# A change to a kernel

A Trainium2 kernel in Tile. Each change is traced through the code before it is run; then its result is given, and at the end why.

## The inputs

From the reference program:

~~~python
kernel_name = 'mk_rec_standalone_d1_rec_9f20fc'
def setup_inputs(seed: int = 0):
    np.random.seed(seed)
    _w = jnp.asarray
    def _rec_inputs():
        import jax
        import jax.numpy as jnp
        _rk = jax.random.key(seed)
        r_sparse_embedding = -9.29491e-06 + 0.100016 * jax.random.normal(jax.random.fold_in(_rk, 1), (1024, 39, 64), jnp.float32)
        return r_sparse_embedding
    r_sparse_embedding = _rec_inputs()
    def _L0_rec_setup():
        import jax, jax.numpy as jnp
        import numpy as np
        B, F, E = (2048, 39, 64)
        HID = [64, 64, 64]
        def _cin_layer(Xk, X0, W, b):
            O = W.shape[0]
            Hk, Fdim = (Xk.shape[1], X0.shape[1])
            Wr = W.reshape(O, Hk, Fdim)
            return jnp.einsum('bhe,bfe,ohf->boe', Xk, X0, Wr) + b[None, :, None]
        key = jax.random.key(seed)
        ks = jax.random.split(key, 10)
        x = jax.random.normal(ks[0], (B, F, E), dtype=jnp.float32) * 0.1
        in0, in12 = (F * F, F * HID[0])
        W0 = jax.random.normal(ks[1], (HID[0], in0), dtype=jnp.float32) * 0.02
        b0 = jnp.zeros((HID[0],), dtype=jnp.float32)
        W1 = jax.random.normal(ks[2], (HID[1], in12), dtype=jnp.float32) * 0.02
        b1 = jnp.zeros((HID[1],), dtype=jnp.float32)
        W2 = jax.random.normal(ks[3], (HID[2], in12), dtype=jnp.float32) * 0.02
        b2 = jnp.zeros((HID[2],), dtype=jnp.float32)
        fc_w = jax.random.normal(ks[4], (1, sum(HID)), dtype=jnp.float32) * 0.05
        fc_b = jnp.zeros((1,), dtype=jnp.float32)
        return {'sparse_embedding': x, 'W0': W0, 'b0': b0, 'W1': W1, 'b1': b1, 'W2': W2, 'b2': b2, 'fc_w': fc_w, 'fc_b': fc_b}
    _L0_rec_all = _L0_rec_setup()
    _L0_rec_in = {k: v for k, v in _L0_rec_all.items() if k in ('W0', 'b0', 'W1', 'b1', 'W2', 'b2', 'fc_w', 'fc_b', )}
    del _L0_rec_all
    return {
        "r_sparse_embedding": r_sparse_embedding,
        "L0_rec_W0": _L0_rec_in["W0"],
        "L0_rec_b0": _L0_rec_in["b0"],
        "L0_rec_W1": _L0_rec_in["W1"],
        "L0_rec_b1": _L0_rec_in["b1"],
        "L0_rec_W2": _L0_rec_in["W2"],
        "L0_rec_b2": _L0_rec_in["b2"],
        "L0_rec_fc_w": _L0_rec_in["fc_w"],
        "L0_rec_fc_b": _L0_rec_in["fc_b"],
    }
~~~

## The kernel

This version passes the check below.

~~~python
from contextlib import ExitStack
import concourse.bass as bass
import concourse.tile as tile
from concourse import mybir
from concourse._compat import with_exitstack
F32 = mybir.dt.float32
AF = mybir.ActivationFunctionType
ALU = mybir.AluOpType
AX = mybir.AxisListType
B, F, E, H = 1024, 39, 64, 64
FH = F * H
NG = 3
K = NG * F
STEP = (0, 15, 9, 6)
BASE = (0, 3, 5, 20)
LAST = 11
PAIRS = ((0, 1), (0, 2), (1, 2), (0, 3), (1, 3), (2, 3))
NCHUNK = len(PAIRS) + 1
MM = 512
SUB = 1024
BLK = 2048
BB = BLK // E
SB = SUB // E
NBLK = B // BB
FW = 2 * F
FX = FW + 2
_dist = sorted(
    min(d % F, -d % F)
    for i, k in PAIRS
    for j in range(NG)
    for d in [(STEP[k] - STEP[i]) * j + BASE[k] - BASE[i]]
)
assert sorted(_dist + [LAST]) == list(range(1, F // 2 + 1))
assert max(2 * s + b for s, b in zip(STEP, BASE)) < F
def rows(t, first, steps, n):
    base = t[:]
    width = base.ap[-1][1] if len(base.ap) == 2 else n
    ap = [[s * width, k] for s, k in steps] + [[1, n]]
    return bass.AP(base.tensor, base.offset + first * width, ap)
@with_exitstack
def cin_kernel(ctx: ExitStack, tc: tile.TileContext, x, w0t, b0, w1, b1, w2, b2, fc_w, fc_b, out):
    nc = tc.nc
    PSUM = bass.MemoryType.PSUM
    DRAM = bass.MemoryType.DRAM
    const = ctx.enter_context(tc.tile_pool(name="const", bufs=1))
    dram = ctx.enter_context(tc.tile_pool(name="dram", bufs=1, space=DRAM))
    xds = ctx.enter_context(tc.tile_pool(name="xds", bufs=4, space=DRAM))
    stage = ctx.enter_context(tc.tile_pool(name="stage", bufs=3))
    rolls = ctx.enter_context(tc.tile_pool(name="rolls", bufs=2))
    prods = ctx.enter_context(tc.tile_pool(name="prods", bufs=4))
    work = ctx.enter_context(tc.tile_pool(name="work", bufs=2))
    psum = ctx.enter_context(tc.tile_pool(name="psum", bufs=4, space=PSUM))
    ctx.enter_context(tc.manual_schedule())
    q = []
    for i in range(2):
        qt = const.tile([K, BLK], F32, name=f"q{i}")
        nc.gpsimd.memset(qt, 1.0)
        q.append(qt)
    xv = x.rearrange("b f e -> f b e")
    xs, xd, r = {}, {}, {}
    def load(n):
        xs[n] = stage.tile([F, BLK], F32, name="xs", tag="xs")
        nc.sync.dma_start(
            xs[n].rearrange("p (b e) -> p b e", e=E), xv[:, n * BB : (n + 1) * BB, :]
        )
    def store(n):
        xd[n] = xds.tile([FW, BLK], F32, name="xd", tag="xd")
        nc.sync.dma_start(xd[n][0:F], xs[n])
        nc.sync.dma_start(xd[n][F:FW], xs[n])
    def roll(n):
        r[n] = [rolls.tile([K, BLK], F32, name=f"r{i}", tag=f"r{i}") for i in range(4)]
        for i in range(4):
            nc.sync.dma_start(r[n][i], rows(xd[n], BASE[i], [(1, F), (STEP[i], NG)], BLK))
        qt = q[n % 2]
        nc.sync.dma_start(qt[0:K:NG], xd[n][LAST : LAST + F])
        nc.sync.dma_start(qt[1:K:NG], xd[n][0:F])
    w2s = const.tile([H, FH], F32, name="w2s")
    nc.sync.dma_start(w2s, w2)
    fc = const.tile([H, 3], F32, name="fc")
    nc.scalar.dma_start(fc, fc_w.rearrange("o (l h) -> h (o l)", h=H))
    w1s = const.tile([H, FH], F32, name="w1s")
    nc.scalar.dma_start(w1s, w1)
    wide0 = dram.tile([FW * FW, H], F32, name="wide0")
    wide0v = wide0.rearrange("(b a) h -> b (a h)", a=FW)
    w0v = w0t.rearrange("b a h -> b (a h)")
    for i in range(2):
        for k in range(2):
            nc.gpsimd.dma_start(
                wide0v[i * F : (i + 1) * F, k * F * H : (k + 1) * F * H], w0v
            )
    bias = const.tile([H, 2], F32, name="bias")
    nc.scalar.dma_start(bias[:, 0:1], b1.rearrange("(h o) -> h o", o=1))
    nc.scalar.dma_start(bias[:, 1:2], b2.rearrange("(h o) -> h o", o=1))
    b0s = const.tile([128, 1], F32, name="b0s")
    nc.scalar.dma_start(b0s[H:128], b0.rearrange("(h o) -> h o", o=1))
    fcb = const.tile([1, 1], F32, name="fcb")
    nc.scalar.dma_start(fcb, fc_b.rearrange("(p o) -> p o", o=1))
    load(0)
    store(0)
    load(1)
    roll(0)
    wa = const.tile([K, NCHUNK, 2 * H], F32, name="wa")
    wb = const.tile([K, NCHUNK, 2 * H], F32, name="wb")
    nc.vector.memset(wa[:, NCHUNK - 1, :], 0.0)
    nc.vector.memset(wb[:, NCHUNK - 1, :], 0.0)
    wfin = const.tile([H + F, 1], F32, name="wfin")
    nc.vector.memset(wfin[0:H], 1.0)
    fc2 = const.tile([H, 32], F32, name="fc2")
    nc.vector.tensor_copy(fc2, fc[:, 2:3].to_broadcast([H, 32]))
    v2 = const.tile([H, FX], F32, name="v2")
    nc.vector.tensor_copy(v2[:, FW:FX], fc[:, 1:2].to_broadcast([H, 2]))
    n8 = 8 * F
    pv = psum.tile([128, 2, MM], F32, name="pv", tag="po")
    for half in range(2):
        for t in range(4):
            g = 4 * half + t
            nc.tensor.matmul(
                pv[32 * t : 32 * t + 32, half, 0:n8],
                fc2,
                w2s[:, g * n8 : (g + 1) * n8],
                start=True,
                stop=True,
            )
    vrow = const.tile([128, 2, n8], F32, name="vrow")
    for half in range(2):
        nc.vector.tensor_copy(vrow[:, half], pv[:, half, 0:n8])
        nc.scalar.dma_start(v2[32 * half : 32 * half + 32, 0:F], vrow[0:128:32, half])
    nc.vector.tensor_copy(v2[:, F:FW], v2[:, 0:F])
    w1v = w1s.rearrange("o (h f) -> o f h", f=F)
    wide = dram.tile([FX * FW, H], F32, name="wide")
    widev = wide.rearrange("(b a) h -> b (a h)", a=FW)
    for g in range(5):
        f0, f1 = 8 * g, min(8 * g + 8, F)
        n = (f1 - f0) * H
        pt = psum.tile([128, SUB], F32, name="pt", tag="po")
        nc.tensor.matmul(pt[0:FX, :n], v2, w1v[:, f0:f1, :], start=True, stop=True)
        part = const.tile([FX, MM], F32, name=f"part{g}")
        nc.vector.tensor_copy(part[:, :n], pt[0:FX, :n])
        for k in range(2):
            nc.scalar.dma_start(widev[:, (k * F + f0) * H : (k * F + f1) * H], part[:, :n])
    def gather(engine, dst, table, i, k, cols):
        first = BASE[k] * FW + BASE[i]
        steps = [(FW + 1, F), (STEP[k] * FW + STEP[i], NG)]
        engine.dma_start(dst[:, cols], rows(table, first, steps, H))
    def line(engine, dst, table, j, cols, first, step):
        engine.dma_start(dst[j:K:NG, NCHUNK - 1, cols], rows(table, first, [(step, F)], H))
    tcol, wcol = slice(0, H), slice(H, 2 * H)
    for c, (i, k) in enumerate(PAIRS):
        gather(nc.gpsimd, wa[:, c], wide0, i, k, wcol)
        gather(nc.gpsimd, wb[:, c], wide0, k, i, wcol)
    line(nc.gpsimd, wa, wide0, 0, wcol, LAST * FW, FW + 1)
    line(nc.gpsimd, wb, wide0, 0, wcol, LAST, FW + 1)
    line(nc.gpsimd, wa, wide0, 1, wcol, 0, FW + 1)
    for c, (i, k) in enumerate(PAIRS):
        gather(nc.scalar, wa[:, c], wide, i, k, tcol)
        gather(nc.sync, wb[:, c], wide, k, i, tcol)
    line(nc.scalar, wa, wide, 0, tcol, LAST * FW, FW + 1)
    line(nc.sync, wb, wide, 0, tcol, LAST, FW + 1)
    line(nc.scalar, wa, wide, 1, tcol, 0, FW + 1)
    line(nc.sync, wa, wide, 2, tcol, FW * FW, 1)
    store(1)
    pc = psum.tile([128, SUB], F32, name="pc", tag="po")
    nc.tensor.matmul(pc[0:F, 0:1], v2[:, 0:F], bias[:, 0:1], start=True, stop=True)
    nc.tensor.matmul(pc[0:1, MM : MM + 1], bias[:, 0:1], fc[:, 1:2], start=True, stop=False)
    nc.tensor.matmul(pc[0:1, MM : MM + 1], bias[:, 1:2], fc[:, 2:3], start=False, stop=True)
    nc.scalar.copy(wfin[H : H + F], pc[0:F, 0:1])
    kfin = const.tile([1, 1], F32, name="kfin")
    nc.scalar.activation(kfin, pc[0:1, MM : MM + 1], AF.Identity, bias=fcb, scale=float(E))
    sums = const.tile([H + F, B], F32, name="sums")
    po, g = {}, {}
    def product(n, c):
        a, b = (r[n][PAIRS[c][0]], r[n][PAIRS[c][1]]) if c < len(PAIRS) else (r[n][0], q[n % 2])
        p = prods.tile([K, BLK], F32, name="p", tag="p")
        nc.vector.tensor_tensor(p, a, b, ALU.mult)
        return p
    def multiply(n, c, p):
        if c == 0:
            po[n] = [psum.tile([128, SUB], F32, name="po", tag="po") for _ in range(BLK // SUB)]
        for m in range(BLK // MM):
            nc.tensor.matmul(
                po[n][m // 2][:, bass.ts(m % 2, MM)],
                wa[:, c, :],
                p[:, bass.ts(m, MM)],
                start=(c == 0),
                stop=(c == NCHUNK - 1),
            )
    def fields(n):
        g[n] = []
        for h in range(BLK // SUB):
            gt = work.tile([H + F, SUB], F32, name="g", tag="g")
            nc.scalar.copy(gt[H : H + F], xs[n][:, bass.ts(h, SUB)])
            g[n].append(gt)
    def finish(n):
        x1 = []
        for h in range(BLK // SUB):
            t = work.tile([H, SUB], F32, name="x1", tag="x1")
            nc.scalar.activation(t, po[n][h][H:128, :], AF.Identity, bias=b0s[H:128])
            x1.append(t)
        for h in range(BLK // SUB):
            gt = g[n][h]
            nc.vector.scalar_tensor_tensor(
                gt[0:H], po[n][h][0:H, :], fc[:, 0:1], x1[h], ALU.add, ALU.mult
            )
            b_at = n * BB + h * SB
            nc.vector.tensor_reduce(
                sums[:, b_at : b_at + SB], gt.rearrange("p (b e) -> p b e", e=E), AX.X, ALU.add
            )
    for n in range(NBLK):
        if n + 1 < NBLK:
            roll(n + 1)
        if n + 2 < NBLK:
            load(n + 2)
            store(n + 2)
        for c in range(NCHUNK):
            p = product(n, c)
            if n == 0:
                nc.vector.tensor_tensor(wa[:, c], wa[:, c], wb[:, c], ALU.add)
            multiply(n, c, p)
            if n > 0 and c == 3:
                finish(n - 1)
        fields(n)
    finish(NBLK - 1)
    y = const.tile([1, B], F32, name="y")
    for m in range(B // MM):
        py = psum.tile([128, SUB], F32, name="py", tag="po")
        nc.tensor.matmul(py[0:1, 0:MM], wfin, sums[:, bass.ts(m, MM)], start=True, stop=True)
        nc.scalar.activation(y[:, bass.ts(m, MM)], py[0:1, 0:MM], AF.Identity, bias=kfin)
    nc.sync.dma_start(out.rearrange("b o -> o b"), y)
def kernel(
    r_sparse_embedding,
    L0_rec_W0,
    L0_rec_b0,
    L0_rec_W1,
    L0_rec_b1,
    L0_rec_W2,
    L0_rec_b2,
    L0_rec_fc_w,
    L0_rec_fc_b,
):
    import numpy as np
    import concourse.bacc as bacc
    from concourse.bass_utils import run_bass_kernel_spmd
    ins = {
        "x": r_sparse_embedding,
        "w0t": np.asarray(L0_rec_W0).reshape(H, F, F).transpose(2, 1, 0),
        "b0": L0_rec_b0,
        "w1": L0_rec_W1,
        "b1": L0_rec_b1,
        "w2": L0_rec_W2,
        "b2": L0_rec_b2,
        "fc_w": L0_rec_fc_w,
        "fc_b": L0_rec_fc_b,
    }
    nc = bacc.Bacc("TRN2", target_bir_lowering=False, num_devices=1)
    arrays, args = {}, []
    for name, a in ins.items():
        a = np.ascontiguousarray(a)
        arrays[f"in_{name}"] = a
        args.append(
            nc.dram_tensor(f"in_{name}", a.shape, mybir.dt.from_np(a.dtype), kind="ExternalInput").ap()
        )
    args.append(nc.dram_tensor("out_y", (B, 1), F32, kind="ExternalOutput").ap())
    with tile.TileContext(nc) as tc:
        cin_kernel(tc, *args)
    r = run_bass_kernel_spmd(nc, [arrays], core_ids=[0])
    return r.results[0]["out_y"]
~~~

## The check

Each version is built for the chip and then run in the instruction-level simulator with its race detector on. The run must end, and the outputs must be finite and agree with the reference within bounds. A version can fail by a data race, a semaphore race, a deadlock, NaN or inf, wrong values, a read of memory that it has not written, or a refusal by the build. The simulator fills memory that was never written with NaN and refuses most reads of bytes that still belong to an earlier tile. Tile gives a tile its slot at its first write; tiles of one tag take their slots in the order in which the code first writes them, while other ready work may be reordered; a deadlock over slots is found when the kernel is built.

## Change 1, to the kernel above

~~~diff
--- before.py
+++ after.py
@@ -44,23 +44,17 @@
     DRAM = bass.MemoryType.DRAM
     const = ctx.enter_context(tc.tile_pool(name="const", bufs=1))
     dram = ctx.enter_context(tc.tile_pool(name="dram", bufs=1, space=DRAM))
-    xds = ctx.enter_context(tc.tile_pool(name="xds", bufs=4, space=DRAM))
-    stage = ctx.enter_context(tc.tile_pool(name="stage", bufs=3))
+    xds = ctx.enter_context(tc.tile_pool(name="xds", bufs=5, space=DRAM))
+    stage = ctx.enter_context(tc.tile_pool(name="stage", bufs=4))
     rolls = ctx.enter_context(tc.tile_pool(name="rolls", bufs=2))
     prods = ctx.enter_context(tc.tile_pool(name="prods", bufs=4))
-    work = ctx.enter_context(tc.tile_pool(name="work", bufs=2))
     psum = ctx.enter_context(tc.tile_pool(name="psum", bufs=4, space=PSUM))
     ctx.enter_context(tc.manual_schedule())
-    q = []
-    for i in range(2):
-        qt = const.tile([K, BLK], F32, name=f"q{i}")
-        nc.gpsimd.memset(qt, 1.0)
-        q.append(qt)
     xv = x.rearrange("b f e -> f b e")
     xs, xd, r = {}, {}, {}
-    def load(n):
+    def load(n, engine):
         xs[n] = stage.tile([F, BLK], F32, name="xs", tag="xs")
-        nc.sync.dma_start(
+        engine.dma_start(
             xs[n].rearrange("p (b e) -> p b e", e=E), xv[:, n * BB : (n + 1) * BB, :]
         )
     def store(n):
@@ -74,98 +68,99 @@
         qt = q[n % 2]
         nc.sync.dma_start(qt[0:K:NG], xd[n][LAST : LAST + F])
         nc.sync.dma_start(qt[1:K:NG], xd[n][0:F])
-    w2s = const.tile([H, FH], F32, name="w2s")
-    nc.sync.dma_start(w2s, w2)
+    wa = const.tile([K, NCHUNK, 2 * H], F32, name="wa")
+    wb = const.tile([K, NCHUNK, 2 * H], F32, name="wb")
     fc = const.tile([H, 3], F32, name="fc")
-    nc.scalar.dma_start(fc, fc_w.rearrange("o (l h) -> h (o l)", h=H))
-    w1s = const.tile([H, FH], F32, name="w1s")
-    nc.scalar.dma_start(w1s, w1)
+    fc2 = const.tile([H, 32], F32, name="fc2")
+    v2 = const.tile([H, FX], F32, name="v2")
+    bias = const.tile([H, 2], F32, name="bias")
+    b0s = const.tile([128, 1], F32, name="b0s")
+    fcb = const.tile([1, 1], F32, name="fcb")
+    wfin = const.tile([H + F, 1], F32, name="wfin")
+    kfin = const.tile([1, 1], F32, name="kfin")
+    q = [const.tile([K, BLK], F32, name=f"q{i}") for i in range(2)]
     wide0 = dram.tile([FW * FW, H], F32, name="wide0")
     wide0v = wide0.rearrange("(b a) h -> b (a h)", a=FW)
-    w0v = w0t.rearrange("b a h -> b (a h)")
-    for i in range(2):
-        for k in range(2):
-            nc.gpsimd.dma_start(
-                wide0v[i * F : (i + 1) * F, k * F * H : (k + 1) * F * H], w0v
-            )
-    bias = const.tile([H, 2], F32, name="bias")
-    nc.scalar.dma_start(bias[:, 0:1], b1.rearrange("(h o) -> h o", o=1))
-    nc.scalar.dma_start(bias[:, 1:2], b2.rearrange("(h o) -> h o", o=1))
-    b0s = const.tile([128, 1], F32, name="b0s")
-    nc.scalar.dma_start(b0s[H:128], b0.rearrange("(h o) -> h o", o=1))
-    fcb = const.tile([1, 1], F32, name="fcb")
-    nc.scalar.dma_start(fcb, fc_b.rearrange("(p o) -> p o", o=1))
-    load(0)
-    store(0)
-    load(1)
-    roll(0)
-    wa = const.tile([K, NCHUNK, 2 * H], F32, name="wa")
-    wb = const.tile([K, NCHUNK, 2 * H], F32, name="wb")
-    nc.vector.memset(wa[:, NCHUNK - 1, :], 0.0)
-    nc.vector.memset(wb[:, NCHUNK - 1, :], 0.0)
-    wfin = const.tile([H + F, 1], F32, name="wfin")
-    nc.vector.memset(wfin[0:H], 1.0)
-    fc2 = const.tile([H, 32], F32, name="fc2")
-    nc.vector.tensor_copy(fc2, fc[:, 2:3].to_broadcast([H, 32]))
-    v2 = const.tile([H, FX], F32, name="v2")
-    nc.vector.tensor_copy(v2[:, FW:FX], fc[:, 1:2].to_broadcast([H, 2]))
-    n8 = 8 * F
-    pv = psum.tile([128, 2, MM], F32, name="pv", tag="po")
-    for half in range(2):
-        for t in range(4):
-            g = 4 * half + t
-            nc.tensor.matmul(
-                pv[32 * t : 32 * t + 32, half, 0:n8],
-                fc2,
-                w2s[:, g * n8 : (g + 1) * n8],
-                start=True,
-                stop=True,
-            )
-    vrow = const.tile([128, 2, n8], F32, name="vrow")
-    for half in range(2):
-        nc.vector.tensor_copy(vrow[:, half], pv[:, half, 0:n8])
-        nc.scalar.dma_start(v2[32 * half : 32 * half + 32, 0:F], vrow[0:128:32, half])
-    nc.vector.tensor_copy(v2[:, F:FW], v2[:, 0:F])
-    w1v = w1s.rearrange("o (h f) -> o f h", f=F)
     wide = dram.tile([FX * FW, H], F32, name="wide")
     widev = wide.rearrange("(b a) h -> b (a h)", a=FW)
-    for g in range(5):
-        f0, f1 = 8 * g, min(8 * g + 8, F)
-        n = (f1 - f0) * H
-        pt = psum.tile([128, SUB], F32, name="pt", tag="po")
-        nc.tensor.matmul(pt[0:FX, :n], v2, w1v[:, f0:f1, :], start=True, stop=True)
-        part = const.tile([FX, MM], F32, name=f"part{g}")
-        nc.vector.tensor_copy(part[:, :n], pt[0:FX, :n])
-        for k in range(2):
-            nc.scalar.dma_start(widev[:, (k * F + f0) * H : (k * F + f1) * H], part[:, :n])
+    prep = tc.tile_pool(name="prep", bufs=1)
+    with prep as prep:
+        w2s = prep.tile([H, FH], F32, name="w2s")
+        w1s = prep.tile([H, FH], F32, name="w1s")
+        nc.sync.dma_start(w2s, w2)
+        nc.scalar.dma_start(fc, fc_w.rearrange("o (l h) -> h (o l)", h=H))
+        nc.scalar.dma_start(w1s, w1)
+        load(0, nc.sync)
+        w0v = w0t.rearrange("b a h -> b (a h)")
+        for i in range(2):
+            for k in range(2):
+                engine = nc.scalar if i else nc.gpsimd
+                engine.dma_start(wide0v[i * F : (i + 1) * F, k * F * H : (k + 1) * F * H], w0v)
+        nc.scalar.dma_start(bias[:, 0:1], b1.rearrange("(h o) -> h o", o=1))
+        nc.scalar.dma_start(bias[:, 1:2], b2.rearrange("(h o) -> h o", o=1))
+        nc.scalar.dma_start(b0s[H:128], b0.rearrange("(h o) -> h o", o=1))
+        nc.scalar.dma_start(fcb, fc_b.rearrange("(p o) -> p o", o=1))
+        store(0)
+        roll(0)
+        for qt in q:
+            nc.gpsimd.memset(qt, 1.0)
+        nc.vector.memset(wa[:, NCHUNK - 1, :], 0.0)
+        nc.vector.memset(wb[:, NCHUNK - 1, :], 0.0)
+        nc.vector.memset(wfin[0:H], 1.0)
+        nc.vector.tensor_copy(fc2, fc[:, 2:3].to_broadcast([H, 32]))
+        nc.vector.tensor_copy(v2[:, FW:FX], fc[:, 1:2].to_broadcast([H, 2]))
+        n8 = 8 * F
+        pv = psum.tile([128, 2, MM], F32, name="pv", tag="po")
+        vrow = prep.tile([128, 2, n8], F32, name="vrow")
+        for half in range(2):
+            for t in range(4):
+                g = 4 * half + t
+                nc.tensor.matmul(
+                    pv[32 * t : 32 * t + 32, half, 0:n8],
+                    fc2,
+                    w2s[:, g * n8 : (g + 1) * n8],
+                    start=True,
+                    stop=True,
+                )
+            nc.vector.tensor_copy(vrow[:, half], pv[:, half, 0:n8])
+            nc.scalar.dma_start(v2[32 * half : 32 * half + 32, 0:F], vrow[0:128:32, half])
+        nc.vector.tensor_copy(v2[:, F:FW], v2[:, 0:F])
+        w1v = w1s.rearrange("o (h f) -> o f h", f=F)
+        for g in range(5):
+            f0, f1 = 8 * g, min(8 * g + 8, F)
+            n = (f1 - f0) * H
+            pt = psum.tile([128, SUB], F32, name="pt", tag="po")
+            nc.tensor.matmul(pt[0:FX, :n], v2, w1v[:, f0:f1, :], start=True, stop=True)
+            part = prep.tile([FX, MM], F32, name=f"part{g}")
+            nc.vector.tensor_copy(part[:, :n], pt[0:FX, :n])
+            for k in range(2):
+                nc.scalar.dma_start(widev[:, (k * F + f0) * H : (k * F + f1) * H], part[:, :n])
     def gather(engine, dst, table, i, k, cols):
         first = BASE[k] * FW + BASE[i]
         steps = [(FW + 1, F), (STEP[k] * FW + STEP[i], NG)]
         engine.dma_start(dst[:, cols], rows(table, first, steps, H))
     def line(engine, dst, table, j, cols, first, step):
         engine.dma_start(dst[j:K:NG, NCHUNK - 1, cols], rows(table, first, [(step, F)], H))
-    tcol, wcol = slice(0, H), slice(H, 2 * H)
-    for c, (i, k) in enumerate(PAIRS):
-        gather(nc.gpsimd, wa[:, c], wide0, i, k, wcol)
-        gather(nc.gpsimd, wb[:, c], wide0, k, i, wcol)
-    line(nc.gpsimd, wa, wide0, 0, wcol, LAST * FW, FW + 1)
-    line(nc.gpsimd, wb, wide0, 0, wcol, LAST, FW + 1)
-    line(nc.gpsimd, wa, wide0, 1, wcol, 0, FW + 1)
-    for c, (i, k) in enumerate(PAIRS):
-        gather(nc.scalar, wa[:, c], wide, i, k, tcol)
-        gather(nc.sync, wb[:, c], wide, k, i, tcol)
-    line(nc.scalar, wa, wide, 0, tcol, LAST * FW, FW + 1)
-    line(nc.sync, wb, wide, 0, tcol, LAST, FW + 1)
-    line(nc.scalar, wa, wide, 1, tcol, 0, FW + 1)
-    line(nc.sync, wa, wide, 2, tcol, FW * FW, 1)
+    def gathers(engine, other, table, cols):
+        for c, (i, k) in enumerate(PAIRS):
+            gather(engine, wa[:, c], table, i, k, cols)
+            gather(engine if c < 4 else other, wb[:, c], table, k, i, cols)
+        line(engine, wa, table, 0, cols, LAST * FW, FW + 1)
+        line(other, wb, table, 0, cols, LAST, FW + 1)
+        line(engine, wa, table, 1, cols, 0, FW + 1)
+    gathers(nc.gpsimd, nc.gpsimd, wide0, slice(H, 2 * H))
+    load(1, nc.gpsimd)
+    load(2, nc.gpsimd)
+    gathers(nc.scalar, nc.sync, wide, slice(0, H))
+    line(nc.sync, wa, wide, 2, slice(0, H), FW * FW, 1)
     store(1)
     pc = psum.tile([128, SUB], F32, name="pc", tag="po")
     nc.tensor.matmul(pc[0:F, 0:1], v2[:, 0:F], bias[:, 0:1], start=True, stop=True)
     nc.tensor.matmul(pc[0:1, MM : MM + 1], bias[:, 0:1], fc[:, 1:2], start=True, stop=False)
     nc.tensor.matmul(pc[0:1, MM : MM + 1], bias[:, 1:2], fc[:, 2:3], start=False, stop=True)
     nc.scalar.copy(wfin[H : H + F], pc[0:F, 0:1])
-    kfin = const.tile([1, 1], F32, name="kfin")
     nc.scalar.activation(kfin, pc[0:1, MM : MM + 1], AF.Identity, bias=fcb, scale=float(E))
+    work = ctx.enter_context(tc.tile_pool(name="work", bufs=2))
     sums = const.tile([H + F, B], F32, name="sums")
     po, g = {}, {}
     def product(n, c):
@@ -205,20 +200,25 @@
             nc.vector.tensor_reduce(
                 sums[:, b_at : b_at + SB], gt.rearrange("p (b e) -> p b e", e=E), AX.X, ALU.add
             )
-    for n in range(NBLK):
-        if n + 1 < NBLK:
-            roll(n + 1)
-        if n + 2 < NBLK:
-            load(n + 2)
-            store(n + 2)
-        for c in range(NCHUNK):
-            p = product(n, c)
-            if n == 0:
-                nc.vector.tensor_tensor(wa[:, c], wa[:, c], wb[:, c], ALU.add)
-            multiply(n, c, p)
-            if n > 0 and c == 3:
-                finish(n - 1)
-        fields(n)
+    AHEAD = 4
+    steps = [(n, c) for n in range(NBLK) for c in range(NCHUNK)]
+    p = {s: product(*s) for s in steps[:AHEAD]}
+    for at, (n, c) in enumerate(steps):
+        if c == 0:
+            if n + 1 < NBLK:
+                roll(n + 1)
+            if n + 2 < NBLK:
+                store(n + 2)
+            if n + 3 < NBLK:
+                load(n + 3, nc.gpsimd)
+            fields(n)
+        if n == 0:
+            nc.vector.tensor_tensor(wa[:, c], wa[:, c], wb[:, c], ALU.add)
+        multiply(n, c, p.pop((n, c)))
+        if c == 0 and n > 0:
+            finish(n - 1)
+        if at + AHEAD < len(steps):
+            p[steps[at + AHEAD]] = product(*steps[at + AHEAD])
     finish(NBLK - 1)
     y = const.tile([1, B], F32, name="y")
     for m in range(B // MM):
~~~

### Trace

1. The diff in order.
 - `xds` goes 4 to 5 and `stage` goes 3 to 4. The `work` pool is opened later, still `bufs=2`.
 - The two `memset(qt, 1.0)` calls leave the top. `load` takes an engine.
 - The const tiles are declared early. `w2s`, `w1s`, `vrow` and `part{g}` move to a pool `prep` that closes.
 - Inside `prep`, the wide0 writes are split over two queues, and `store(0)` and `roll(0)` precede the `q` memsets. The halves of `pv` are copied out one by one.
 - `gathers` replaces the gather loops. `load(1)` and `load(2)` go on gpsimd.
 - The main loop becomes 224 steps with `AHEAD = 4`. `fields(n)` and `finish(n - 1)` both move to `c == 0`.

2. Space per partition.
 - Const: wa and wb 7168, q 16384, sums and y 8192, small tiles 640, giving 32384.
 - Stage is 32768, rolls 8 * 8192 = 65536, prods 32768. The subtotal is 163456.
 - Prep is 9984 * 2 + 2496 + 5 * 2048 = 32704, for 196160.
 - If `work` (16384) did not reuse prep's bytes, the total would be 212544. The Trainium skill (SBUF) gives 224 KiB less a 16 KiB scratch, so about 208 KiB. It fits by about 300 bytes even then, and by far more with reuse.

3. Prep contents. `w2s` and `w1s` are loaded before their matmuls, and `vrow[:, half]` is written before its DMA. `pv` half 0 is read while half 1 is a different slice of 2 KiB, so another bank. The `v2` columns 0:39 arrive by two DMAs, 39:78 by copy and 78:80 by the earlier copy, so all 80 columns exist before `pt`. No byte is missing.

4. Wide tables. The four wide0 writes cover row halves i and column halves k, disjoint and complete. `gathers` covers the same six pairs for both tables. It issues `line` for wa rows 0 and 1 and wb row 0, and the wide table's extra row 2 line remains. The last chunk of both tiles is zeroed before. Tile tracks the DRAM dependence whichever queue issues, so the engine change alone loses nothing.

5. Does `q[0]` hold the fields when block 0 uses it? `roll(0)` issues `nc.sync.dma_start(qt[0:K:NG], ...)` and `qt[1:K:NG]`. After it comes `for qt in q: nc.gpsimd.memset(qt, 1.0)`. The memset covers all 117 partitions of `q[0]`. The tracked order is DMA and then memset, so the rows holding x[f+11] and x[f] become 1.0. `product(0, 6)` then computes `r[0][0] * 1.0` on lines 0 and 1. `q[1]` is memset before `roll(1)`, so it is right, and `roll(2)` rewrites `q[0]`. Block 0, which is batches 0 to 31, gets terms about 0.1 in size where products about 0.01 belong. That is finite and wrong, if the kernel runs.

6. Product slots. `prods` has 4 slots and four products are written before the loop. At `at = 0`, `multiply(0, 0)` reads slot 0 and then `product(0, 4)` asks for it. At `at = 100` the multiply again precedes the product that reuses its slot, and the last four steps add none. This ring moves.

7. Rolls. `roll(1)` takes the second set. `product(1, 0)` is issued at `at = 3`, after `roll(1)`. At n = 1, `roll(2)` needs set 0, whose last reader `product(0, 6)` was issued at `at = 2`. The same holds for `q[0]`. At n = 31 no roll is issued.

8. Stage. Loads 0, 1 and 2 precede the loop, and `load(3)` fills slot 4 at n = 0. At n = 1, `load(4)` reuses `xs[0]`, read by `store(0)` and `fields(0)`, both issued earlier. `store(n + 2)` at n = 1 reads `xs[3]`, which was loaded at n = 0. Here every release is ahead of its request.

9. PSUM. At n = 1, `multiply(1, 0)` takes two "po" slots of four. `po[0]` holds the other two, and earlier users such as `pc` are finished. `finish(0)` follows and frees `po[0]`, so `po[2]` finds room.

10. Work slots, tag "g". Can `fields(1)` get its tiles? The slots number 2, and each `fields(n)` writes two tiles through `nc.scalar.copy(gt[H : H + F], ...)`.
 - At (0, 0), `fields(0)` fills both slots.
 - The readers of `g[0]` are the `scalar_tensor_tensor` and `tensor_reduce` in `finish(0)`.
 - At (1, 0) the code order is `fields(1)`, then `multiply(1, 0)`, then `finish(0)`.
 - The first copy of `fields(1)` is the third write of tag "g" and needs slot 0, which is freed only by the `tensor_reduce` of `finish(0)`.

11. Can `finish(0)` run ahead of that copy? Its vector op needs `x1[h]`, made by `nc.scalar.activation(t, po[n][h][H:128, :], ...)`. That sits on ScalarE behind the waiting `fields(1)` copy in the written order, under `tc.manual_schedule()`. The Trainium skill (PSUM page) says ScalarE's queue is strict FIFO. The chain is: copy of `fields(1)` waits for reduce of `finish(0)`, which waits for the x1 activation of `finish(0)`, which is queued behind the copy. That is a cycle. The old loop had `finish(n - 1)` at c == 3 and `fields(n)` after c == 6, so the release came first. If the scheduler moved the activation forward, the cycle would vanish and step 5 would decide.

12. Weighing. Two faults stand. The slot cycle of steps 10 and 11 is met at n = 1 while the build hands out slots, before any number is compared. The erased `q[0]` of step 5 shows only in a finished run. A pass would need both to be harmless, and the second is not on any order. The forecast is a deadlock over the two "g" slots, with wrong values in the first 32 batches as the alternative if the written order on ScalarE is relaxed.

Verdict before the run: it deadlocks (chance of passing: 2 in 100).

### Result

The version deadlocked.

~~~text
DeadlockException: Deadlock detected!
Tile g_315 (needed by I-316, InstTensorCopy from kernel.py::186) is waiting for a slot of tag 'g' (without tag= or offset=, a tile's tag is its name) of pool 'work' (bufs=2); all of that tag's slots are held by g_245, g_247.
Tile xs_384 (needed by I-385, InstDMACopy from kernel.py::57) is waiting for a slot of tag 'xs' (without tag= or offset=, a tile's tag is its name) of pool 'stage' (bufs=4); all of that tag's slots are held by xs_189, xs_191, xs_243, xs_313.
Tile r0_371 (needed by I-375, InstDMACopy from kernel.py::67) is waiting for a slot of tag 'r0' (without tag= or offset=, a tile's tag is its name) of pool 'rolls' (bufs=2); all of that tag's slots are held by r0_230, r0_300.
If the tiles on a line above must be live at the same time, raise bufs= for their tag or give some of them another tag.
  line 263, in kernel: with tile.TileContext(nc) as tc:
~~~

## Trying a fix

Steps 10 and 11 found it: `g_315` is `fields(1)`'s first copy, and `g_245` and `g_247` are the tiles of `fields(0)`, so `fields(n)` must follow `finish(n - 1)`. `xs_384` and `r0_371` are stuck behind it. Step 5's late memset needs mending too.

~~~diff
--- before.py
+++ after.py
@@ -102,7 +102,7 @@
         nc.scalar.dma_start(fcb, fc_b.rearrange("(p o) -> p o", o=1))
         store(0)
-        roll(0)
         for qt in q:
             nc.gpsimd.memset(qt, 1.0)
+        roll(0)
         nc.vector.memset(wa[:, NCHUNK - 1, :], 0.0)
         nc.vector.memset(wb[:, NCHUNK - 1, :], 0.0)
@@ -212,10 +212,11 @@
             if n + 3 < NBLK:
                 load(n + 3, nc.gpsimd)
-            fields(n)
         if n == 0:
             nc.vector.tensor_tensor(wa[:, c], wa[:, c], wb[:, c], ALU.add)
         multiply(n, c, p.pop((n, c)))
-        if c == 0 and n > 0:
-            finish(n - 1)
+        if c == 0:
+            if n > 0:
+                finish(n - 1)
+            fields(n)
         if at + AHEAD < len(steps):
             p[steps[at + AHEAD]] = product(*steps[at + AHEAD])
~~~

The x1 activations now precede the copies of `fields(n)`, so both "g" slots are freed before they are wanted. `load(n + 3, nc.gpsimd)` still needs only `fields(n - 1)`, written one block earlier. `roll(0)` now overwrites the ones in `q[0]`. Two `po` tiles per block fit four slots. The remaining risk is something in the reuse of prep's bytes by `work` or in the queue changes; the space total of 212544 leaves that small. Chance of passing: 88 in 100.

The patched version passed the check.

The run confirms both moves together; neither was tested alone, and the patched version was not run on a chip. The patch cures both faults and gives up only `fields(n)` before `finish(n - 1)` and the `q` memsets after `roll(0)`. The forecast's "needs only `fields(n - 1)`" is false: the slot of `load(n + 3, nc.gpsimd)` also waits for the two DMAs of `store(n - 1)`. Raising `bufs` of `work` to 4 would also break the slot cycle, though not the memset fault; it takes 16384 bytes more than the 212544 counted in step 2, so it would fit only if `work` reused bytes of `prep`, and it was not run.

## Why change 1 failed

Under `tc.manual_schedule()`, a slot request must not precede, in an engine's written order, work that its release depends on. The Trainium skill's PSUM page gives strict FIFO for ScalarE. The first kernel was protected by `finish(n - 1)` at `c == 3` and `fields(n)` after the chunk loop.

The second fault has its own rule: Tile keeps overlapping writes of one tile in the order written, so a fill with ones has to come before the rows that replace part of it. The first kernel filled `q` at the top, before `roll(0)`.

On a chip. The build stops while the instructions are being ordered, so no program exists and nothing reaches a chip.

The trace in hindsight. The trace reached the real cause, and steps 10 and 11 decided it. One detail of step 10 is false: it calls the `scalar_tensor_tensor` in `finish(0)` a reader of `g[0]`, but that op writes `gt[0:H]` and reads `po`, `fc` and `x1`. Only the `tensor_reduce` reads the tile, and the cycle stands unchanged. The failing build settles the doubt of step 11: the activation was not moved ahead of the copy. The second fault, of step 5, never showed in a run, since the build stopped first; the patched version removes it as well, so its wrong values rest on the code alone.

To carry over. When a change moves the first write of a ring tile ahead of the block that reads the previous holders, compare the slot count with the tiles held. Then check whether anything in the releasing chain is queued behind the waiting write on an in-order engine, or otherwise waits for that write. After a deadlock at build, mend also the value faults that the code shows, since no run has reached them.
